# A change to a kernel

A Trainium2 kernel in Tile for eight cores. Each change is traced through the code before it is run; then its result is given, and at the end why.

## The inputs

From the reference program:

~~~python
kernel_name = 'mk_prb_d1_jaxref_r8_1775c2'
~~~

The reference program's inputs, by name, type and shape, before any split over the cores:

~~~text
L0_attn_hidden_states: bfloat16 [8, 256, 128]
L0_attn_Wq: bfloat16 [128, 128]
L0_attn_Wf: bfloat16 [128, 128]
L0_attn_Wi: bfloat16 [128, 128]
L0_attn_g_weight: bfloat16 [128]
L0_attn_Wo: bfloat16 [128, 128]
L0_ffn_centroids: bfloat16 [8, 128]
L0_ffn_Wp: bfloat16 [128, 128]
L0_ffn_bp: bfloat16 [128]
L0_ffn_W1: bfloat16 [8, 128, 512]
L0_ffn_b1: bfloat16 [8, 512]
L0_ffn_W2: bfloat16 [8, 512, 128]
L0_ffn_b2: bfloat16 [8, 128]
~~~

## The kernel

This version passes the check below.

~~~python
import math
import concourse.bass as bass
import concourse.tile as tile
from concourse import mybir
from concourse.libnrt import (
    PhysicalAddress,
    get_dma_mask_from_physical,
    logical_to_physical_core_id,
)
F32 = mybir.dt.float32
F16 = mybir.dt.float16
BF16 = mybir.dt.bfloat16
U32 = mybir.dt.uint32
ALU = mybir.AluOpType
ACT = mybir.ActivationFunctionType
ENG = mybir.EngineType
H = 8
DK = 16
D = 128
T = 256
E = 8
F = 512
PE_BIAS = (0, 1, 3)
NP = 8
def input_shard_spec():
    return {"L0_attn_hidden_states": (("core_a", "core_b", "hbm"), None, None)}
def kernel(tc: tile.TileContext, ins: dict, outs: list) -> None:
    nc = tc.nc
    out = outs[0]
    x_d = ins["L0_attn_hidden_states"]
    V, S, P, PE, SP = nc.vector, nc.scalar, nc.gpsimd, nc.tensor, nc.sync
    with (
        tc.sbuf_pool(name="const", bufs=1) as cp,
        tc.sbuf_pool(name="work", bufs=1) as wp,
        tc.tile_pool(name="dram", bufs=1, space=bass.MemoryType.DRAM) as drp,
        tc.psum_pool(name="ph", bufs=2) as php,
        tc.psum_pool(name="py", bufs=2) as pyp,
        tc.psum_pool(name="pd", bufs=2) as pdp,
        tc.psum_pool(name="pr", bufs=1) as prp,
        tc.psum_pool(name="po", bufs=1) as pop,
        tc.manual_schedule(engines={ENG.PE, ENG.Activation, ENG.DVE, ENG.Pool, ENG.SP}),
    ):
        x = cp.tile([128, 2, D], BF16, name="x")
        wf = cp.tile([D, D], BF16, name="wf")
        wq = cp.tile([D, D], BF16, name="wq")
        wi = cp.tile([D, D], BF16, name="wi")
        wo = cp.tile([D, D], BF16, name="wo")
        wpj = cp.tile([D, D], BF16, name="wpj")
        gw = cp.tile([D, 1], BF16, name="gw")
        bp = cp.tile([D, 1], BF16, name="bp")
        cen = cp.tile([128, D], BF16, name="cen")
        b1r = cp.tile([128, F], BF16, name="b1r")
        b2 = cp.tile([128, 2, D], BF16, name="b2")
        w1 = cp.tile([D, E, F], BF16, name="w1")
        w2 = cp.tile([128, E, 4, D], BF16, name="w2")
        land = cp.tile([128, 8, 2 * D], BF16, name="land")
        onesf = cp.tile([128, 128], F32, name="onesf")
        onesb = cp.tile([128, 1], BF16, name="onesb")
        identf = cp.tile([128, 128], F32, name="identf")
        identb = cp.tile([128, 128], BF16, name="identb")
        iden16 = cp.tile([128, 128], F16, name="iden16")
        bo = cp.tile([128, H], BF16, name="bo")
        pwn = cp.tile([128, 2], F32, name="pwn")
        pwh = cp.tile([128, 4], F32, name="pwh")
        epst = cp.tile([128, 1], F32, name="epst")
        iot = cp.tile([128, E], U32, name="iot")
        xT = cp.tile([D, T + 1], F16, name="xT")
        dx = cp.tile([D, T], F16, name="dx")
        wie = cp.tile([D, NP, H, DK], BF16, name="wie")
        dum = cp.tile([128, 512], BF16, name="dum")
        scr = cp.tile([128, 2], F32, name="scr")
        combp = wp.tile([128, 128], F32, name="combp")
        w1v = ins["L0_ffn_W1"].rearrange("e d f -> d e f")
        w2v = ins["L0_ffn_W2"].rearrange("e (p j) d -> p e j d", j=4)
        SP.dma_start(out=x[:], in_=x_d[0].rearrange("(p i) d -> p i d", i=2))
        V.memset(cen[:].bitcast(U32), 0)
        S.dma_start(out=cen[0:E, :], in_=ins["L0_ffn_centroids"][:, :])
        SP.dma_start(out=wi[:], in_=ins["L0_attn_Wi"][:, :])
        S.dma_start(out=wf[:], in_=ins["L0_attn_Wf"][:, :])
        V.memset(dum[:].bitcast(U32), 0)
        V.memset(epst[:], 1e-5)
        V.memset(xT[:, 0:1], 0.0)
        V.memset(land[:].bitcast(F32), 0.0)
        V.memset(onesb[:], 1.0)
        V.memset(b1r[:].bitcast(U32), 0)
        SP.dma_start(out=wpj[:], in_=ins["L0_ffn_Wp"][:, :])
        SP.dma_start(out=wq[:], in_=ins["L0_attn_Wq"][:, :])
        SP.dma_start(out=bp[:], in_=ins["L0_ffn_bp"][:].rearrange("(p o) -> p o", o=1))
        SP.dma_start(out=b1r[0:E, :], in_=ins["L0_ffn_b1"][:, :])
        SP.dma_start(out=w1[:, 0:1], in_=w1v[:, 0:1])
        SP.dma_start(out=w2[:, 0:1], in_=w2v[:, 0:1])
        SP.dma_start(out=w1[:, 1:3], in_=w1v[:, 1:3])
        SP.dma_start(out=w1[:, 3:5], in_=w1v[:, 3:5])
        SP.dma_start(out=w2[:, 1:5], in_=w2v[:, 1:5])
        P.memset(onesf[:], 1.0)
        P.affine_select(out=identf[:], in_=onesf[:], pattern=[[-1, 128]], compare_op=ALU.is_equal,
                        fill=0.0, base=0, channel_multiplier=1)
        P.tensor_copy(iden16[:], identf[:])
        P.tensor_copy(identb[:], identf[:])
        P.memset(pwn[:], -0.5)
        P.memset(pwh[:], 0.5)
        P.memset(bo[:], 0.125)
        P.affine_select(out=bo[:], in_=bo[:], pattern=[[-DK, H]], compare_op=ALU.is_ge,
                        fill=0.0, base=0, channel_multiplier=1)
        P.affine_select(out=bo[:], in_=bo[:], pattern=[[DK, H]], compare_op=ALU.is_ge,
                        fill=0.0, base=DK - 1, channel_multiplier=-1)
        P.iota(iot[:], pattern=[[1, E]], base=0, channel_multiplier=0)
        P.memset(b2[:].bitcast(U32), 0)
        qv = cp.tile([128, 2, D + 4], BF16, name="qv")
        left = 1e-5 * D
        for k in range(4):
            m, ex = math.frexp(left**0.5)
            c = math.floor(m * 256) / 256 * 2.0**ex if k < 3 else 0.0
            P.memset(qv[:, :, D + k : D + k + 1], c)
            left -= c * c
        P.memset(combp[:], 0.0)
        warm = php.tile([128, 512], F32, name="warm", tag="h")
        for n in [512] * 6 + [128] * 4:
            PE.matmul(warm[:, 0:n], lhsT=dum[:, 0:128], rhs=dum[:, 0:n], start=True, stop=True)
        cj = wp.tile([128, D], F16, name="cj")
        cs = wp.tile([128, 1], F32, name="cs")
        cm_ = wp.tile([128, 1], F32, name="cm_")
        ci = wp.tile([128, 1], F32, name="ci")
        csq = wp.tile([128, D], BF16, name="csq")
        wiv = wi[:].rearrange("d (h j) -> d j h", j=DK)
        def widen(c, eng):
            dst = wie[:, 4 * c : 4 * c + 4]
            src = wiv[:, 4 * c : 4 * c + 4].unsqueeze(3).to_broadcast([D, 4, H, DK])
            eng.tensor_copy(dst, src)
        st = wp.tile([128, 2, 6], F32, name="st")
        mv = wp.tile([128, 2, 2], F32, name="mv")
        for i in range(2):
            V.bn_stats(out=st[:, i], in_=x[:, i])
        for i in range(2):
            V.bn_aggr(out=mv[:, i], in_=st[:, i])
        V.scalar_tensor_tensor(csq[:], in0=cen[:], scalar=1.0, in1=cen[:], op0=ALU.mult, op1=ALU.mult, accum_out=cs[:])
        xc = wp.tile([128, 2, D], F16, name="xc")
        dg = wp.tile([128, 2, 128], F16, name="dg")
        rstd = wp.tile([128, 2], F32, name="rstd")
        for i in range(2):
            V.tensor_scalar(xc[:, i], x[:, i], mv[:, i, 0:1], None, op0=ALU.subtract)
        S.activation(rstd[:], mv[:, :, 1], ACT.Abs_reciprocal_sqrt, bias=epst[:])
        S.activation(scr[:, 1:2], epst[:], ACT.Gelu)
        widen(0, P)
        P.tensor_scalar(cm_[:], cs[:], 1e-14, None, op0=ALU.max)
        P.tensor_tensor(ci[:], cm_[:], pwn[:, 0:1], op=ALU.pow)
        P.tensor_scalar(ci[:], ci[:], 0.95, 1.0, op0=ALU.mult, op1=ALU.min)
        P.tensor_scalar(cj[:], cen[:], ci[:], None, op0=ALU.mult)
        widen(1, P)
        for i in range(2):
            V.tensor_scalar(dg[:, i], iden16[:], rstd[:, i : i + 1], None, op0=ALU.mult)
        xtp = [pop.tile([D, 128], F32, name="xtp0", tag="o"), pyp.tile([D, 128], F32, name="xtp1", tag="y")]
        for i in range(2):
            PE.matmul(xtp[i][:], lhsT=xc[:, i], rhs=dg[:, i], start=True, stop=True)
        rps = prp.tile([128, 5, 16], F32, name="rps", tag="r")
        PE.matmul(rps[:, 2, 0:8], lhsT=cs[:].to_broadcast([128, 128]), rhs=identf[:, 0:8], start=True, stop=True)
        xTt = xT[:, 1 : T + 1]
        xTi = [xT[:, 1 + i : T + 1 : 2] for i in range(2)]
        V.tensor_copy(xT[:, 1 : T + 1 : 2], xtp[0][:])
        V.tensor_copy(xT[:, 2 : T + 1 : 2], xtp[1][:])
        fps = pdp.tile([128, T], F32, name="fps", tag="d")
        for i in range(2):
            PE.matmul(fps[:, i::2], lhsT=wf[:], rhs=xTi[i], start=True, stop=True)
        V.tensor_tensor(dx[:], xT[:, 0:T], xTt, op=ALU.subtract)
        xp = pyp.tile([D, T], F32, name="xp", tag="y")
        PE.matmul(xp[:], lhsT=wpj[:], rhs=xTt, start=True, stop=True)
        dall = pop.tile([128, T], F32, name="dall", tag="o")
        tf = wp.tile([128, T], F32, name="tf")
        a = wp.tile([128, T], F32, name="a")
        tq = wp.tile([128, T], F32, name="tq")
        q = wp.tile([128, T], BF16, name="q")
        bpf = wp.tile([D, 1], F32, name="bpf")
        xps = wp.tile([D, T], F16, name="xps")
        xpq = wp.tile([D, T], BF16, name="xpq")
        dtiles = {}
        def dpair(j2):
            dps = pdp.tile([128, 2, T], F32, name="dps", tag="d")
            for jj in range(2):
                PE.matmul(dps[:, jj], lhsT=wie[:, 2 * j2 + jj].rearrange("d h k -> d (h k)"), rhs=dx[:],
                          start=True, stop=True)
            dtiles[j2] = dps
        us = wp.tile([128, DK, T], BF16, name="us")
        qus = wp.tile([128, DK, T], BF16, name="qus")
        dsb = wp.tile([128, T], F16, name="dsb")
        dram = drp.tile([128, T], F16, name="ddram")
        dd = wp.tile([128, DK - NP, T], F16, name="dd")
        def scan(j):
            src = dtiles[j // 2][:, j % 2] if j < NP else dd[:, j - NP]
            V.tensor_tensor_scan(us[:, j], src, a[:], 0.0, op0=ALU.add, op1=ALU.mult)
        def qmul(j, eng, n=1):
            if n == 1:
                eng.tensor_tensor(qus[:, j], us[:, j], q[:], op=ALU.mult)
            else:
                eng.tensor_tensor(qus[:, j : j + n], us[:, j : j + n],
                                  q[:].unsqueeze(1).to_broadcast([128, n, T]), op=ALU.mult)
        hps_of = {}
        hs = wp.tile([128, 2 * E, 2, T], BF16, name="hs")
        def mm1(n):
            e, h2 = divmod(n, 2)
            hps = php.tile([128, 2, T], F32, name="hps", tag="h")
            for k in range(2):
                j = 2 * h2 + k
                PE.matmul(hps[:, k], lhsT=w1[:, e, j::4], rhs=xTt, start=True, stop=n not in PE_BIAS)
                if n in PE_BIAS:
                    PE.matmul(hps[:, k], lhsT=b1r[:, j::4], rhs=identb[:, e : e + 1].to_broadcast([128, T]),
                              start=False, stop=True)
            hps_of[n] = hps
        def gelu(n):
            e, h2 = divmod(n, 2)
            if n in PE_BIAS:
                S.activation(hs[:, n], hps_of[n][:], ACT.Gelu)
                return
            for k in range(2):
                S.activation(hs[:, n, k], hps_of[n][:, k], ACT.Gelu,
                             bias=b1f[:, e, 2 * h2 + k : 2 * h2 + k + 1])
        yps = {}
        def mm2(n):
            e, h2 = divmod(n, 2)
            g = e // 2
            if n % 4 == 0:
                yps[g] = pyp.tile([128, 2, 2, D], F32, name="yps", tag="y")
            if n == 14:
                yps[4] = php.tile([128, 1, 2, D], F32, name="ylast", tag="h")
            dst = yps[4][:, 0] if e == 7 else yps[g][:, e % 2]
            first, last = (n % 2 == 0, n % 2 == 1) if e >= 6 else (n % 4 == 0, n % 4 == 3)
            for i in range(2):
                for k in range(2):
                    PE.matmul(dst[:, i], lhsT=hs[:, n, k, i::2], rhs=w2[:, e, 2 * h2 + k],
                              start=(first and i == 0 and k == 0),
                              stop=(last and i == 1 and k == 1), skip_group_check=True)
        otok = {}
        def open_otok(i, pool, tag):
            otok[i] = pool.tile([128, D + 4], F32, name="otok", tag=tag)
            PE.matmul(otok[i][:], lhsT=identb[:], rhs=qv[:, min(i, 1)], start=True, stop=False, skip_group_check=True)
        def red(j, ii=(0, 1, 2)):
            for i in ii:
                PE.matmul(otok[i][:, j:D:DK], lhsT=qus[:, j, min(i, 1) :: 2], rhs=bo[:], start=False,
                          stop=(j == DK - 1), skip_group_check=True)
        yc = wp.tile([128, E // 2, 2, 2, D], BF16, name="yc")
        def combine(u, eng, n=2):
            e = u // 2
            src = (yps[4][:] if e == 7 else yps[e // 2][:]).rearrange("p e i d -> p (e i) d")
            src = src[:, (u - 14 if e == 7 else u % 4) :][:, 0:n]
            dst = yc[:].rearrange("p g e i d -> p (g e i) d")[:, u : u + n]
            if eng is S:
                for k in range(n):
                    S.activation(dst[:, k], src[:, k], ACT.Copy, scale=combp[:, u + k : u + k + 1])
            else:
                eng.tensor_tensor(dst, src, combp[:, u : u + n].unsqueeze(2).to_broadcast([128, n, D]), op=ALU.mult)
        def gather(e):
            PE.matmul(rest_ps[:], lhsT=identb[:], rhs=yc[:, e // 2, e % 2].rearrange("p i d -> p (i d)"),
                      start=False, stop=(e == 6), skip_group_check=True)
        rt = wp.tile([128, 2, 9], F32, name="rt")
        ss = wp.tile([128, 2], F32, name="ss")
        sm = wp.tile([128, 2], F32, name="sm")
        xn2 = wp.tile([128, 2], F32, name="xn2")
        cn2 = wp.tile([128, E], F32, name="cn2")
        omc = wp.tile([128, E], F32, name="omc")
        base = wp.tile([128, 2, E], F32, name="base")
        df = wp.tile([128, 2, E], F32, name="df")
        dn = wp.tile([128, 2, E], F32, name="dn")
        na = wp.tile([128, 2, E], F32, name="na")
        mx = wp.tile([128, 2, 8], F32, name="mx")
        mi = wp.tile([128, 2, 8], U32, name="mi")
        ar = wp.tile([128, 2, 2], F32, name="ar")
        zm = wp.tile([128, 2, 2], F32, name="zm")
        z = wp.tile([128, 2, 2], F32, name="z")
        zs = wp.tile([128, 2], F32, name="zs")
        rc = wp.tile([128, 2], F32, name="rc")
        tw = wp.tile([128, 2, 2], F32, name="tw")
        cm = wp.tile([128, 2, 2, E], F32, name="cm")
        comb = combp[:, 0:16].rearrange("p (e i) -> p i e", i=2)
        cT = wp.tile([D, E], F16, name="cT")
        b1f = wp.tile([128, E, 4], F32, name="b1f")
        gwf = wp.tile([D, 1], F32, name="gwf")
        wog = wp.tile([D, D], BF16, name="wog")
        S.activation(bpf[:], bp[:], ACT.Copy)
        S.activation(tf[:], fps[:], ACT.Tanh, scale=0.5)
        S.activation(xps[:], xp[:], ACT.Identity, bias=bpf[:])
        S.activation(xpq[:], xp[:], ACT.Square, bias=bpf[:])
        V.tensor_scalar(cn2[:], rps[:, 2, 0:8], 0.9025, None, op0=ALU.min)
        V.tensor_scalar(omc[:], rps[:, 2, 0:8], 0.9025, 1.0, op0=ALU.min, op1=ALU.subtract)
        V.tensor_scalar(a[:], tf[:], 0.5, 0.5, op0=ALU.mult, op1=ALU.add)
        dpair(0)
        for j in range(4):
            PE.matmul(rps[:, 3 + j // 2, 8 * (j % 2) : 8 * (j % 2) + 8], lhsT=b1r[:, j::4], rhs=identb[:, 0:E],
                      start=True, stop=True)
        V.tensor_copy(b1f[:].rearrange("p e j -> p j e"), rps[:, 3:5].rearrange("p a (j e) -> p (a j) e", e=E))
        qps = pyp.tile([128, T], F32, name="qps", tag="y")
        PE.matmul(qps[:], lhsT=wq[:], rhs=xTt, start=True, stop=True)
        mm1(0)
        PE.matmul(dall[:], lhsT=wi[:], rhs=dx[:], start=True, stop=True)
        ctp = pdp.tile([D, 128], F16, name="ctp", tag="d")
        PE.transpose(ctp[:], cj[:], iden16[:])
        S.activation(tq[:], qps[:], ACT.Tanh, scale=0.5)
        for i in range(2):
            PE.matmul(rps[:, i, 0:1], lhsT=xpq[:, i::2], rhs=onesb[:], start=True, stop=True)
        scan(0)
        V.tensor_scalar(ss[:], rps[:, 0:2, 0], 1e-14, None, op0=ALU.max)
        V.tensor_scalar(xn2[:], rps[:, 0:2, 0], 0.9025, None, op0=ALU.min)
        mm1(1)
        gelu(0)
        S.activation(cT[:], ctp[:, 0:E], ACT.Copy)
        mm1(2)
        for i in range(2):
            PE.matmul(rps[:, i, 1:9], lhsT=xps[:, i::2], rhs=cT[:], start=True, stop=True)
        dpair(1)
        S.activation(dsb[:], dall[:], ACT.Copy)
        SP.dma_start(out=dram[:], in_=dsb[:])
        SP.dma_start(out=w1[:, 5:8], in_=w1v[:, 5:8])
        for i in range(2):
            SP.dma_start(out=b2[i : 16 : 2, i], in_=ins["L0_ffn_b2"][:, :])
        SP.dma_start(out=gw[:], in_=ins["L0_attn_g_weight"][:].rearrange("(p o) -> p o", o=1))
        SP.dma_start(out=wo[:], in_=ins["L0_attn_Wo"][:, :])
        src = dram[:].rearrange("(h j) t -> h j t", j=DK)[:, NP:].unsqueeze(1).to_broadcast([H, DK, DK - NP, T])
        for c in range(2):
            SP.dma_start(out=dd[:, 4 * c : 4 * c + 4], in_=src[:, :, 4 * c : 4 * c + 4])
            if c == 0:
                SP.dma_start(out=w2[:, 5:8], in_=w2v[:, 5:8])
        gelu(1)
        scan(1)
        V.scalar_tensor_tensor(dn[:], in0=xn2[:].unsqueeze(2).to_broadcast([128, 2, E]), scalar=1.0,
                               in1=omc[:].unsqueeze(1).to_broadcast([128, 2, E]), op0=ALU.subtract, op1=ALU.mult)
        V.scalar_tensor_tensor(q[:], in0=tq[:], scalar=1.0, in1=qps[:], op0=ALU.add, op1=ALU.mult)
        V.tensor_scalar(dn[:], dn[:], 1e-7, None, op0=ALU.add)
        V.tensor_copy(rt[:, :, 0:8], rps[:, 0:2, 1:9])
        P.tensor_tensor(sm[:], ss[:], pwn[:], op=ALU.pow)
        P.tensor_tensor(base[:], xn2[:].unsqueeze(2).to_broadcast([128, 2, E]),
                        cn2[:].unsqueeze(1).to_broadcast([128, 2, E]), op=ALU.add)
        P.tensor_scalar(sm[:], sm[:], -1.9, -2.0, op0=ALU.mult, op1=ALU.max)
        P.tensor_tensor(df[:], rt[:, :, 0:8], sm[:].unsqueeze(2).to_broadcast([128, 2, E]), op=ALU.mult)
        V.reciprocal(dn[:], dn[:])
        P.tensor_tensor(df[:], df[:], base[:], op=ALU.add)
        P.tensor_tensor(df[:], df[:], dn[:], op=ALU.mult)
        P.tensor_scalar(na[:], df[:], 5e-8, -2.0, op0=ALU.max, op1=ALU.mult)
        qmul(0, P)
        dpair(2)
        scan(2)
        gelu(2)
        scan(3)
        for i in range(2):
            V.max(out=mx[:, i], in_=na[:, i])
        V.max_index(out=mi[:, 0], in_max=mx[:, 0], in_values=na[:, 0])
        V.scalar_tensor_tensor(zm[:], in0=mx[:, :, 0:2], scalar=-2.0, in1=mx[:, :, 0:2], op0=ALU.add, op1=ALU.mult)
        V.max_index(out=mi[:, 1], in_max=mx[:, 1], in_values=na[:, 1])
        P.tensor_scalar(ar[:], mx[:, :, 0:2], -1.0, 1.0, op0=ALU.mult, op1=ALU.add)
        P.tensor_tensor(z[:], zm[:], pwh[:].rearrange("p (a b) -> p a b", a=2), op=ALU.pow)
        mm1(3)
        mm2(0)
        gelu(3)
        mm1(4)
        vq = pop.tile([128, 2, D + H], F32, name="vq", tag="o")
        for i in range(2):
            PE.matmul(vq[:, i, 0:D], lhsT=xTi[i], rhs=wi[:], start=True, stop=True)
        for i in range(2):
            PE.matmul(vq[:, i, D:], lhsT=q[:, i::2], rhs=bo[:], start=True, stop=True)
        sqs = wp.tile([128, 2, H], F32, name="sqs")
        mm2(1)
        scan(4)
        V.tensor_tensor(cm[:], iot[:].unsqueeze(1).unsqueeze(1).to_broadcast([128, 2, 2, E]),
                        mi[:, :, 0:2].unsqueeze(3).to_broadcast([128, 2, 2, E]), op=ALU.is_equal)
        P.tensor_tensor(z[:], z[:], ar[:], op=ALU.add)
        P.tensor_tensor(zs[:], z[:, :, 0], z[:, :, 1], op=ALU.add)
        gelu(4)
        S.activation(sqs[:], vq[:, :, D:], ACT.Copy)
        scan(5)
        mm1(5)
        dpair(3)
        gelu(5)
        mm1(6)
        mm2(2)
        mm2(3)
        scan(6)
        V.reciprocal(rc[:], zs[:])
        V.tensor_tensor(qv[:, :, 0:D].rearrange("p i (h j) -> p i h j", j=DK),
                        vq[:, :, 0:D].rearrange("p i (h j) -> p i h j", j=DK),
                        sqs[:].unsqueeze(3).to_broadcast([128, 2, H, DK]), op=ALU.mult)
        for k in range(2):
            V.tensor_tensor(tw[:, :, k], rc[:], z[:, :, 1 - k], op=ALU.mult)
        V.tensor_scalar(gwf[:], gw[:], D**0.5, None, op0=ALU.mult)
        for j in (1, 2):
            qmul(j, P)
        V.tensor_tensor(cm[:], cm[:], tw[:].unsqueeze(3).to_broadcast([128, 2, 2, E]), op=ALU.mult)
        P.tensor_tensor(comb, cm[:, :, 0], cm[:, :, 1], op=ALU.add)
        for j in (3, 4):
            qmul(j, P)
        scan(7)
        gelu(6)
        qmul(5, P)
        qmul(6, P)
        mm1(7)
        mm2(4)
        qmul(7, P)
        gelu(7)
        scan(8)
        combine(0, V, 4)
        mm1(8)
        mm2(5)
        qmul(8, P)
        gelu(8)
        mm1(9)
        mm2(6)
        scan(9)
        qmul(9, P)
        gelu(9)
        mm1(10)
        mm2(7)
        combine(4, V, 3)
        scan(10)
        qmul(10, P)
        gelu(10)
        mm1(11)
        cbp = prp.tile([128, 128], F32, name="cbp", tag="r")
        PE.transpose(cbp[:], combp[:], identf[:])
        open_otok(0, pop, "o")
        open_otok(1, pdp, "d")
        open_otok(2, pdp, "d")
        red(0)
        red(1)
        cbT = wp.tile([128, 128], BF16, name="cbT")
        scan(11)
        qmul(11, P)
        gelu(11)
        S.activation(cbT[:], cbp[:], ACT.Copy)
        mm1(12)
        mm2(8)
        red(2)
        red(3)
        red(4)
        gelu(12)
        mm1(13)
        mm2(9)
        rest_ps = prp.tile([128, T], F32, name="rest_ps", tag="r")
        PE.matmul(rest_ps[:], lhsT=identb[:], rhs=x[:].rearrange("p i d -> p (i d)"),
                  start=True, stop=False, skip_group_check=True)
        for i in range(2):
            PE.matmul(rest_ps[:, 128 * i : 128 * i + 128], lhsT=cbT[:], rhs=b2[:, i], start=False, stop=False,
                      skip_group_check=True)
        scan(12)
        qmul(12, P)
        gelu(13)
        combine(7, S, 1)
        mm1(14)
        mm2(10)
        gather(0)
        gather(1)
        scan(13)
        gelu(14)
        mm1(15)
        mm2(11)
        gather(2)
        red(5)
        red(6)
        red(7)
        mm2(12)
        scan(14)
        gelu(15)
        combine(8, S, 2)
        combine(10, S, 2)
        mm2(13)
        red(8)
        red(9)
        red(10)
        mm2(14)
        gather(3)
        mm2(15)
        red(11)
        combine(12, S, 2)
        scan(15)
        qmul(13, V)
        qmul(14, V)
        qmul(15, V)
        combine(14, V)
        red(12)
        red(13)
        red(14)
        red(15)
        for e in (4, 5, 7, 6):
            gather(e)
        osb = wp.tile([128, 2, D + 4], BF16, name="osb")
        osq = wp.tile([128, 2, D + 4], BF16, name="osq")
        os2 = wp.tile([128, 2], F32, name="os2")
        rs = wp.tile([128, 2], F32, name="rs")
        S.activation(osq[:, 1], otok[2][:], ACT.Square, accum_out=os2[:, 1:2])
        S.activation(wog[:], wo[:], ACT.Copy, scale=gwf[:])
        V.tensor_copy(osb[:, 1, 0:D], otok[1][:, 0:D])
        V.tensor_copy(osb[:, 0], otok[0][:])
        V.scalar_tensor_tensor(osq[:, 0], in0=osb[:, 0], scalar=1.0, in1=osb[:, 0], op0=ALU.mult, op1=ALU.mult,
                               accum_out=os2[:, 0:1])
        with tc.collective(replica_groups=[list(range(8))], shared_outs=[land[:]], sems=1) as cc:
            for i in (1, 0):
                P.tensor_tensor(rs[:, i : i + 1], os2[:, i : i + 1], pwn[:, 0:1], op=ALU.pow)
            rest = wp.tile([128, T], F32, name="rest")
            S.activation(rest[:], rest_ps[:], ACT.Copy)
            otp = {}
            oT = wp.tile([D, 2, 128], BF16, name="oT")
            aps = {}
            for i in (1, 0):
                otp[i] = pyp.tile([D, 128], BF16, name="otp", tag="y")
                PE.transpose(otp[i][:], osb[:, i, 0:D], identb[:])
                V.tensor_copy(oT[:, i], otp[i][:])
            for i, pool, tag in ((1, php, "h"), (0, pop, "o")):
                aps[i] = pool.tile([128, D], F32, name="aps", tag=tag)
                PE.matmul(aps[i][:], lhsT=oT[:, i], rhs=wog[:], start=True, stop=True)
            mine = wp.tile([128, 2, D], BF16, name="mine")
            for i in (1, 0):
                V.scalar_tensor_tensor(mine[:, i], in0=aps[i][:], scalar=rs[:, i : i + 1],
                                       in1=rest[:, D * i : D * i + D], op0=ALU.mult, op1=ALU.add)
            outv = out.rearrange("r (p i) d -> p r (i d)", i=2)
            mine_f = mine[:].rearrange("p i d -> p (i d)")
            SP.dma_start(out=outv[:, 0], in_=mine_f)
            for arm in tc.SwitchCoreId([mybir.EngineType.Pool]):
                rank = arm.logical % 8
                base = arm.logical - rank
                root = logical_to_physical_core_id(base, arm.node_id_4, trn_type="TRN2")
                phys = int(arm) % 128
                if rank == 0:
                    total = 0
                    for r in range(1, 8):
                        src = logical_to_physical_core_id(base + r, arm.node_id_4, trn_type="TRN2")
                        total += bin(get_dma_mask_from_physical(src, root)).count("1")
                    cc.wait_entry_barrier(synchronizes=[land[:]])
                    cc.wait_inc(cc.sems[0], total, acquire=[land[:]])
                else:
                    pa = PhysicalAddress.from_phys(root, node_id=arm.node_id_4)
                    cc.remote_dma(land[:, rank, :], mine_f, remote_sem=cc.sems[0], pid=pa.pnc,
                                  routing_id=pa.rid, dma_engine_mask=get_dma_mask_from_physical(phys, root))
        SP.dma_start(out=outv[:, 1:8], in_=land[:, 1:8])
~~~

## The check

Each version is built for the chip and then run in the instruction-level simulator with its race detector on. The run must end, and the outputs must be finite and agree with the reference within bounds. A version can fail by a data race, a semaphore race, a deadlock, NaN or inf, wrong values, a read of memory that it has not written, or a refusal by the build. The simulator fills memory that was never written with NaN and refuses most reads of bytes that still belong to an earlier tile. Tile gives a tile its slot at its first write; tiles of one tag take their slots in the order in which the code first writes them, while other ready work may be reordered; a deadlock over slots is found when the kernel is built.

## Change 1, to the kernel above

~~~diff
--- before.py
+++ after.py
@@ -70,6 +70,9 @@
         dum = cp.tile([128, 512], BF16, name="dum")
         scr = cp.tile([128, 2], F32, name="scr")
         combp = wp.tile([128, 128], F32, name="combp")
+        dsb = wp.tile([128, T + 2], F16, name="dsb")
+        ax = wp.tile([128, 3, T + 2], F32, name="ax")
+        dd = wp.tile([128, DK - NP, T + 2], F16, name="dd")
         w1v = ins["L0_ffn_W1"].rearrange("e d f -> d e f")
         w2v = ins["L0_ffn_W2"].rearrange("e (p j) d -> p e j d", j=4)
         SP.dma_start(out=x[:], in_=x_d[0].rearrange("(p i) d -> p i d", i=2))
@@ -82,6 +85,7 @@
         V.memset(xT[:, 0:1], 0.0)
         V.memset(land[:].bitcast(F32), 0.0)
         V.memset(onesb[:], 1.0)
+        V.memset(ax[:, :, 0:2], 0.0)
         V.memset(b1r[:].bitcast(U32), 0)
         SP.dma_start(out=wpj[:], in_=ins["L0_ffn_Wp"][:, :])
         SP.dma_start(out=wq[:], in_=ins["L0_attn_Wq"][:, :])
@@ -114,6 +118,7 @@
             P.memset(qv[:, :, D + k : D + k + 1], c)
             left -= c * c
         P.memset(combp[:], 0.0)
+        P.memset(dsb[:, 0:2], 0.0)
         warm = php.tile([128, 512], F32, name="warm", tag="h")
         for n in [512] * 6 + [128] * 4:
             PE.matmul(warm[:, 0:n], lhsT=dum[:, 0:128], rhs=dum[:, 0:n], start=True, stop=True)
@@ -166,7 +171,7 @@
         PE.matmul(xp[:], lhsT=wpj[:], rhs=xTt, start=True, stop=True)
         dall = pop.tile([128, T], F32, name="dall", tag="o")
         tf = wp.tile([128, T], F32, name="tf")
-        a = wp.tile([128, T], F32, name="a")
+        a = ax[:, 0, 2:]
         tq = wp.tile([128, T], F32, name="tq")
         q = wp.tile([128, T], BF16, name="q")
         bpf = wp.tile([D, 1], F32, name="bpf")
@@ -179,19 +184,21 @@
                 PE.matmul(dps[:, jj], lhsT=wie[:, 2 * j2 + jj].rearrange("d h k -> d (h k)"), rhs=dx[:],
                           start=True, stop=True)
             dtiles[j2] = dps
-        us = wp.tile([128, DK, T], BF16, name="us")
+        us = wp.tile([128, DK, T + 2], BF16, name="us")
         qus = wp.tile([128, DK, T], BF16, name="qus")
-        dsb = wp.tile([128, T], F16, name="dsb")
-        dram = drp.tile([128, T], F16, name="ddram")
-        dd = wp.tile([128, DK - NP, T], F16, name="dd")
-        def scan(j):
-            src = dtiles[j // 2][:, j % 2] if j < NP else dd[:, j - NP]
-            V.tensor_tensor_scan(us[:, j], src, a[:], 0.0, op0=ALU.add, op1=ALU.mult)
+        dram = drp.tile([128, T + 2], F16, name="ddram")
+        def scan(j, n=1):
+            if j < NP:
+                V.tensor_tensor_scan(us[:, j, 2:], dtiles[j // 2][:, j % 2], a, 0.0, op0=ALU.add, op1=ALU.mult)
+            else:
+                u, d, r = [v.rearrange("p n t -> p (n t)") for v in
+                           (us[:, j : j + n], dd[:, j - NP : j - NP + n], ax[:, 0:n])]
+                V.tensor_tensor_scan(u, d, r, 0.0, op0=ALU.add, op1=ALU.mult)
         def qmul(j, eng, n=1):
             if n == 1:
-                eng.tensor_tensor(qus[:, j], us[:, j], q[:], op=ALU.mult)
+                eng.tensor_tensor(qus[:, j], us[:, j, 2:], q[:], op=ALU.mult)
             else:
-                eng.tensor_tensor(qus[:, j : j + n], us[:, j : j + n],
+                eng.tensor_tensor(qus[:, j : j + n], us[:, j : j + n, 2:],
                                   q[:].unsqueeze(1).to_broadcast([128, n, T]), op=ALU.mult)
         hps_of = {}
         hs = wp.tile([128, 2 * E, 2, T], BF16, name="hs")
@@ -280,8 +287,9 @@
         S.activation(xpq[:], xp[:], ACT.Square, bias=bpf[:])
         V.tensor_scalar(cn2[:], rps[:, 2, 0:8], 0.9025, None, op0=ALU.min)
         V.tensor_scalar(omc[:], rps[:, 2, 0:8], 0.9025, 1.0, op0=ALU.min, op1=ALU.subtract)
-        V.tensor_scalar(a[:], tf[:], 0.5, 0.5, op0=ALU.mult, op1=ALU.add)
+        V.tensor_scalar(a, tf[:], 0.5, 0.5, op0=ALU.mult, op1=ALU.add)
         dpair(0)
+        P.tensor_copy(ax[:, 1:, 2:], a.unsqueeze(1).to_broadcast([128, 2, T]))
         for j in range(4):
             PE.matmul(rps[:, 3 + j // 2, 8 * (j % 2) : 8 * (j % 2) + 8], lhsT=b1r[:, j::4], rhs=identb[:, 0:E],
                       start=True, stop=True)
@@ -305,14 +313,14 @@
         for i in range(2):
             PE.matmul(rps[:, i, 1:9], lhsT=xps[:, i::2], rhs=cT[:], start=True, stop=True)
         dpair(1)
-        S.activation(dsb[:], dall[:], ACT.Copy)
+        S.activation(dsb[:, 2:], dall[:], ACT.Copy)
         SP.dma_start(out=dram[:], in_=dsb[:])
         SP.dma_start(out=w1[:, 5:8], in_=w1v[:, 5:8])
         for i in range(2):
             SP.dma_start(out=b2[i : 16 : 2, i], in_=ins["L0_ffn_b2"][:, :])
         SP.dma_start(out=gw[:], in_=ins["L0_attn_g_weight"][:].rearrange("(p o) -> p o", o=1))
         SP.dma_start(out=wo[:], in_=ins["L0_attn_Wo"][:, :])
-        src = dram[:].rearrange("(h j) t -> h j t", j=DK)[:, NP:].unsqueeze(1).to_broadcast([H, DK, DK - NP, T])
+        src = dram[:].rearrange("(h j) t -> h j t", j=DK)[:, NP:].unsqueeze(1).to_broadcast([H, DK, DK - NP, T + 2])
         for c in range(2):
             SP.dma_start(out=dd[:, 4 * c : 4 * c + 4], in_=src[:, :, 4 * c : 4 * c + 4])
             if c == 0:
@@ -378,36 +386,32 @@
         for k in range(2):
             V.tensor_tensor(tw[:, :, k], rc[:], z[:, :, 1 - k], op=ALU.mult)
         V.tensor_scalar(gwf[:], gw[:], D**0.5, None, op0=ALU.mult)
-        for j in (1, 2):
-            qmul(j, P)
+        qmul(1, P, 2)
         V.tensor_tensor(cm[:], cm[:], tw[:].unsqueeze(3).to_broadcast([128, 2, 2, E]), op=ALU.mult)
         P.tensor_tensor(comb, cm[:, :, 0], cm[:, :, 1], op=ALU.add)
-        for j in (3, 4):
-            qmul(j, P)
+        for j in (3, 5):
+            qmul(j, P, 2)
         scan(7)
+        combine(0, V, 4)
+        scan(8, 2)
+        qmul(7, P, 2)
         gelu(6)
-        qmul(5, P)
-        qmul(6, P)
         mm1(7)
         mm2(4)
-        qmul(7, P)
         gelu(7)
-        scan(8)
-        combine(0, V, 4)
         mm1(8)
         mm2(5)
-        qmul(8, P)
         gelu(8)
         mm1(9)
         mm2(6)
-        scan(9)
-        qmul(9, P)
         gelu(9)
         mm1(10)
         mm2(7)
         combine(4, V, 3)
-        scan(10)
-        qmul(10, P)
+        scan(10, 3)
+        scan(13, 3)
+        qmul(9, P, 2)
+        qmul(11, P, 2)
         gelu(10)
         mm1(11)
         cbp = prp.tile([128, 128], F32, name="cbp", tag="r")
@@ -418,8 +422,6 @@
         red(0)
         red(1)
         cbT = wp.tile([128, 128], BF16, name="cbT")
-        scan(11)
-        qmul(11, P)
         gelu(11)
         S.activation(cbT[:], cbp[:], ACT.Copy)
         mm1(12)
@@ -436,15 +438,12 @@
         for i in range(2):
             PE.matmul(rest_ps[:, 128 * i : 128 * i + 128], lhsT=cbT[:], rhs=b2[:, i], start=False, stop=False,
                       skip_group_check=True)
-        scan(12)
-        qmul(12, P)
         gelu(13)
         combine(7, S, 1)
         mm1(14)
         mm2(10)
         gather(0)
         gather(1)
-        scan(13)
         gelu(14)
         mm1(15)
         mm2(11)
@@ -453,7 +452,6 @@
         red(6)
         red(7)
         mm2(12)
-        scan(14)
         gelu(15)
         combine(8, S, 2)
         combine(10, S, 2)
@@ -466,10 +464,7 @@
         mm2(15)
         red(11)
         combine(12, S, 2)
-        scan(15)
-        qmul(13, V)
-        qmul(14, V)
-        qmul(15, V)
+        qmul(13, V, 3)
         combine(14, V)
         red(12)
         red(13)
~~~

### Trace

1. Hunks in order.
 - Allocations: `dsb` [128, 258] F16, `ax` [128, 3, 258] F32 and `dd` [128, 8, 258] F16 are now created early in `wp`.
 - `V.memset(ax[:, :, 0:2], 0.0)` and `P.memset(dsb[:, 0:2], 0.0)` are added.
 - `a` becomes the view `ax[:, 0, 2:]`; the old tile goes.
 - `us` grows to [128, 16, 258], `dram` to [128, 258]; `scan` gains `n`; `qmul` reads `us[..., 2:]`.
 - `a` is written as a view; `P.tensor_copy` fills `ax[:, 1:, 2:]`.
 - `dsb[:, 2:]` is written by ScalarE; the broadcast `src` has rows of T + 2.
 - Scans 8 to 15 become `scan(8, 2)`, `scan(10, 3)`, `scan(13, 3)`; products become pairs and one triple; `combine(0, V, 4)` moves ahead of `gelu(6)`.
 - The single scans and products further down are removed. No PSUM tile, tag or explicit semaphore changes.

2. Arithmetic of a joined scan. The recurrence is `op0=ALU.add, op1=ALU.mult`, so s = (d + s) * a. For `scan(10, 3)` the flat length is 3 * 258 = 774. Positions 0, 1, 258, 259, 516 and 517 are pads. Does state leak from row 10 into row 11? At position 258 the third operand is `ax[:, 1, 0]` = 0, so s = (0 + s) * 0 = 0 for finite s. Position 260 then gives (d0 + 0) * a0, which is what a fresh scan from 0.0 gives. Pads sit in front in all three operands: `us`, `dd` and `ax` each have rows of 258 with data from index 2. The rows align.

3. Who writes `ax` before the scans read it? Pads of all three rows: `V.memset(ax[:, :, 0:2], 0.0)`. Row 0 data: `V.tensor_scalar(a, tf[:], 0.5, 0.5, ...)`. Rows 1 and 2: `P.tensor_copy(ax[:, 1:, 2:], a.unsqueeze(1).to_broadcast([128, 2, T]))`, shape [128, 2, 256] on both sides. `scan(8, 2)` reads `ax[:, 0:2]`, and the triples read `ax[:, 0:3]`. Every byte has a writer earlier in program order. The GpSimd copy and the VectorE scan are on different engines, but both go through the tile `ax`, so the dependency is tracked and gets a wait. The copy is SBUF to SBUF, so the rule that GpSimd cannot reach PSUM, which the Trainium skill's PSUM page states, is not touched.

4. Pads of `dd`. `P.memset(dsb[:, 0:2], 0.0)` gives zeros, `S.activation(dsb[:, 2:], dall[:], ACT.Copy)` gives columns 2 to 257, and the store moves all 258 to `dram`. Could the store leave before the GpSimd memset lands? It reads all of `dsb[:]`, so it depends on both writers. The load depends on the store through the `dram` tile; the Trainium skill's DMA page makes the completion semaphore, not queue position, the ordering, and the tile dependency supplies that wait. No unwritten DRAM column remains to bring NaN into (d + s) * 0.

5. Load shape. `dram[:].rearrange("(h j) t -> h j t", j=DK)[:, NP:]` is [8, 8, 258], broadcast to [8, 16, 8, 258]. For c = 0, `src[:, :, 0:4]` has 8 * 16 * 4 * 258 elements against `dd[:, 0:4]` with 128 * 4 * 258: equal. For c = 1 the rows are 4 to 7. Partition 16h + k receives rows j = 8 to 15 of head h, as the index `dd[:, j - NP]` requires. The four rows are adjacent, so the inner run is 1032 elements, 2064 bytes.

6. Coverage by hand. First: `scan(8, 2)` reads `dd[:, 0:2]` and writes `us` 8 and 9. Middle: `scan(10, 3)` reads `dd[:, 2:5]`, spanning both loads, and writes 10 to 12. Last: `scan(13, 3)` reads `dd[:, 5:8]` and writes 13 to 15. Rows 0 to 7 come from single scans into `us[:, j, 2:]`. Their pads stay unwritten; is one read? `qmul` uses `us[:, j, 2:]` or `us[:, j : j + n, 2:]`, never columns 0 or 1, and flat views are write targets only for rows 8 up. No pad of a low row is read.

7. Products. `qmul(0, P)`, then pairs at 1, 3, 5, 7, 9 and 11, then `qmul(13, V, 3)`: rows 0 to 15 once each. Pair (7, 8) follows `scan(7)` and `scan(8, 2)`; pair (9, 10) follows `scan(10, 3)`; pair (11, 12) has its rows from the same scan; the triple follows `scan(13, 3)`. In the `n > 1` branch, output, input and `q[:].unsqueeze(1).to_broadcast([128, n, T])` are all [128, n, 256]. All operands start at partition 0, so the quadrant hazard on the Trainium skill's VectorE page does not arise. The 2-column offset is 4 bytes in bf16, element aligned.

8. Moved combine. `combine(0, V, 4)` reads `yps[0]`, complete after `mm2(3)`, and `combp[:, 0:4]`, written by `P.tensor_tensor(comb, ...)`. Both are earlier in the code. On GpSimd, the sum waits behind `qmul(1, P, 2)`, which needs scans 1 and 2 only, long past on VectorE. Its `cm` input comes from VectorE before `scan(7)`. No loop between the two queues forms.

9. Cross-queue waits further on. VectorE runs `combine(4, V, 3)`, waiting for `mm2(7)`, then both triples. PE reaches `red(0)` after `mm2(7)`; `red(8)` to `red(10)` need pair 9, hence `scan(10, 3)`, whose only inputs are loads and `ax`. `yps[2]` at `mm2(8)` needs `yps[0]` free, which the earlier combine provides; `yps[3]` at `mm2(12)` needs `combine(4, V, 3)` and `combine(7, S, 1)`, both ahead. `otok[1]` and `otok[2]` take the `d` slots after scans 4 to 7. `red(13)` follows the VectorE triple. `combine(14, V)` waits for `mm2(15)`, and nothing ahead of that matmul waits on the triple. The graph has no cycle.

10. Remaining operands. `a` has no leftover `a[:]` use in `scan`; the first-eight branch passes `a`. The dtypes of the scan are unchanged: F16 or PSUM F32, F32, bf16 out. SBUF growth is 2072 + 64 + 4 + 32 bytes per partition, small.

11. Weighing: the riskiest new access is the joined scan across row borders, with pads coming through DRAM and `ax` rows from GpSimd. `V.memset(ax[:, :, 0:2], 0.0)` and `P.memset(dsb[:, 0:2], 0.0)`, with tracked tile dependencies, close it. No fault was found, so a pass is the forecast, with a little doubt left for builder handling of the new views.

Verdict before the run: it passes the check (chance of passing: 90 in 100).

### Result

The version passed the check.

## Why change 1 passed

A near version read memory that it had not written, or went out of bounds:

~~~text
concourse.bass_interp.WorkerFailure: Worker process crashed during simulation: 1 (exit code 1), 2 (exit code 1), 3 (exit code 1), 4 (exit code 1), 5 (exit code 1), 6 (exit code 1), 7 (exit code 1), 8 (exit code 1)
Worker 1 raised RuntimeError: Attempt to read data for sbuf tensor us_250 (id: 56) accessed memory that's partially uninitialized
(The other workers' errors are in this exception's `raised`, and on stderr.)
~~~

From that version to this one:

~~~diff
--- before.py
+++ after.py
@@ -406,5 +406,4 @@
         mm2(6)
         gelu(9)
-        qmul(9, P, 2)
         mm1(10)
         mm2(7)
@@ -412,4 +411,5 @@
         scan(10, 3)
         scan(13, 3)
+        qmul(9, P, 2)
         qmul(11, P, 2)
         gelu(10)
~~~

The place most easily broken is the pair at 9, which straddles two scans. `qmul(9, P, 2)` reads `us[:, 9:11, 2:]`. Row 9 comes from `scan(8, 2)`, but row 10 comes only from `scan(10, 3)`. Here that product is written after `scan(10, 3)` and `scan(13, 3)`, so both rows have a writer before the read and Tile can wait for it.

In the near version `qmul(9, P, 2)` stood between `gelu(9)` and `mm1(10)`, ahead of `scan(10, 3)`. Tile derives a read's wait from writes already traced, so for row 10 there was none to wait for. Worker 1, the one whose message is printed, stopped on `us_250` with memory "partially uninitialized", which fits row 9 written and row 10 not. The message names the tensor, not the instruction; the diff names the reader, since the moved line is the only difference between the versions and the run passes with it moved. The deciding rule, writer before reader in the code, rests on the code and the message.

The row borders hold too: the zeros in `ax[:, :, 0:2]` reset the scan state, and the zeros in the `dsb` pads keep unwritten memory out of that product.

On a chip. No chip run of this version is shown, and a pass in the simulator leaves that open.

The trace in hindsight. Step 7 decided it with "pair (9, 10) follows `scan(10, 3)`", the order that the near version lacks. Step 6's coverage of rows 8 to 15 gave the writers.

Step 9 has a slip: "`red(8)` to `red(10)` need pair 9". `red(8)` reads `qus` row 8, written by `qmul(7, P, 2)`; only `red(9)` and `red(10)` need pair 9. The absence of a cycle does not depend on it.

Step 11 named the joined scan across row borders as the riskiest access, while the neighbouring failure lay in a product that crossed scan groups. The pass settles, for the simulator, the doubt about builder handling of the new views.

To carry over. When per-row producers and consumers are regrouped with different group borders, list for each grouped consumer every row it reads and check that the producer of each of these rows is written earlier in the code.
